# A change to a kernel

A Trainium2 kernel in raw Bass. Each change is traced through the code before it is run; then its result is given, and at the end why.

## The inputs

From the reference program:

~~~python
kernel_name = 'mk_metaformer_d1_conv_nchw128_r2_545e35'
_drawn_inputs = setup_inputs
def setup_inputs(seed: int=0):
    np.random.seed(seed)
    _w = jnp.asarray
    def _rec_inputs():
        import jax
        import jax.numpy as jnp
        _gk = jax.random.key(seed)
        x = -0.000125 + 0.9999 * jax.random.normal(jax.random.fold_in(_gk, 1), (4, 64, 128, 128), jnp.float32)
        return x
    x = _rec_inputs()
    def _L0_conv_setup():
        import jax, jax.numpy as jnp
        import numpy as np
        def _conv1x1(x, W, b):
            return jnp.einsum('oc,bchw->bohw', W, x) + b[None, :, None, None]
        key = jax.random.key(seed)
        ks = jax.random.split(key, 9)
        B, Cin, H, W = (4, 64, 128, 128)
        Ck, Cv = (64, 64)
        s = 0.02
        return {'x': jax.random.normal(ks[0], (B, Cin, H, W), dtype=jnp.float32), 'Wk': jax.random.normal(ks[1], (Ck, Cin), dtype=jnp.float32) * s, 'bk': jax.random.normal(ks[2], (Ck,), dtype=jnp.float32) * s, 'Wq': jax.random.normal(ks[3], (Ck, Cin), dtype=jnp.float32) * s, 'bq': jax.random.normal(ks[4], (Ck,), dtype=jnp.float32) * s, 'Wv': jax.random.normal(ks[5], (Cv, Cin), dtype=jnp.float32) * s, 'bv': jax.random.normal(ks[6], (Cv,), dtype=jnp.float32) * s, 'Wr': jax.random.normal(ks[7], (Cin, Cv), dtype=jnp.float32) * s, 'br': jax.random.normal(ks[8], (Cin,), dtype=jnp.float32) * s, 'head_count': 8}
    _L0_conv_all = _L0_conv_setup()
    _L0_conv_in = {k: v for k, v in _L0_conv_all.items() if k in ('Wk', 'bk', 'Wq', 'bq', 'Wv', 'bv', 'Wr', 'br')}
    del _L0_conv_all
    def _L0_ffn_setup():
        import jax, jax.numpy as jnp
        import numpy as np
        B, N, D, C, E, K = (8, 4096, 64, 64, 8, 2)
        key = jax.random.key(seed)
        k0, k1, k2 = jax.random.split(key, 3)
        x = jax.random.normal(k0, (B, N, D), dtype=jnp.float32)
        router_w = jax.random.normal(k1, (D, E), dtype=jnp.float32) * 0.05
        router_b = jnp.zeros((E,), dtype=jnp.float32)
        expert_w = jax.random.normal(k2, (E, D, C), dtype=jnp.float32) * (1.0 / np.sqrt(D))
        expert_b = jnp.zeros((E, C), dtype=jnp.float32)
        return {'x': x, 'router_w': router_w, 'router_b': router_b, 'expert_w': expert_w, 'expert_b': expert_b}
    _L0_ffn_all = _L0_ffn_setup()
    _L0_ffn_in = {k: v for k, v in _L0_ffn_all.items() if k in ('router_w', 'router_b', 'expert_w', 'expert_b')}
    del _L0_ffn_all
    return {'x': x, 'L0_conv_Wk': _L0_conv_in['Wk'], 'L0_conv_bk': _L0_conv_in['bk'], 'L0_conv_Wq': _L0_conv_in['Wq'], 'L0_conv_bq': _L0_conv_in['bq'], 'L0_conv_Wv': _L0_conv_in['Wv'], 'L0_conv_bv': _L0_conv_in['bv'], 'L0_conv_Wr': _L0_conv_in['Wr'], 'L0_conv_br': _L0_conv_in['br'], 'L0_ffn_router_w': _L0_ffn_in['router_w'], 'L0_ffn_router_b': _L0_ffn_in['router_b'], 'L0_ffn_expert_w': _L0_ffn_in['expert_w'], 'L0_ffn_expert_b': _L0_ffn_in['expert_b']}
def setup_inputs(seed=0):
    import zlib
    import numpy as np
    out = dict(_drawn_inputs(seed))
    spreads = {'L0_ffn_router_b': (0.0, 0.1), 'L0_ffn_expert_b': (0.0, 0.295)}
    factors = {'L0_conv_br': 3.255}
    for name, (base, spread) in spreads.items():
        noise = np.random.default_rng([zlib.crc32(name.encode()), seed]).standard_normal(out[name].shape)
        drawn = base * np.exp(spread * noise) if base else spread * noise
        out[name] = jnp.asarray(drawn.astype(out[name].dtype))
    for name, factor in factors.items():
        out[name] = (out[name] * factor).astype(out[name].dtype)
    return out
~~~

## The kernel

This version passes the check below. Parts that the changes do not touch are left out, as marked.

~~~python
from contextlib import ExitStack
import numpy as np
import concourse.bass as bass
from concourse import mybir
ALU = mybir.AluOpType
ACT = mybir.ActivationFunctionType
AX_X = mybir.AxisListType.X
F32 = mybir.dt.float32
F16 = mybir.dt.float16
BF16 = mybir.dt.bfloat16
P = 128
BATCH, C, HW = 4, 64, 128 * 128
HEADS = 8
E = 8
S = 2
NT = 512
NJ = NT // P
TPB = HW // (S * NT)
TILES = BATCH * TPB
GR = NJ * S
SE = S * E
CHUNKS = E // 2 * S
KIND = 8
LO = 2.0 ** -11
EPS_CONV, EPS_FFN = 1e-6, 1e-5
BIG = 1e30
QUAD = 4
QUADS = TPB // QUAD
QJ, QG = QUAD * NJ, QUAD * GR
PAIRS = E // 2
AHEAD_STEPS = 6
AHEAD = 2
NLG = SE + S
def constants():
    eye = np.eye(P, dtype=np.float32)
    half = np.arange(P) // C
    same = (half[:, None] == half[None, :]).astype(np.float32)
    centre = eye - same / C
    ch = np.arange(P) % C
    heads = (ch[:, None] // (C // HEADS) == ch[None, :] // (C // HEADS)).astype(np.float32)
    both = (ch[:, None] == ch[None, :]).astype(np.float32)
# ... lines 42 to 50 left out
    bias_rows = np.zeros((P, P), np.float32)
# ... lines 52 to 62 left out
def metaformer_block(nc, x, Wk, bk, Wq, bq, Wv, bv, Wr, br, router_w, router_b, expert_w, expert_b,
# ... lines 64 to 66 left out
    with ExitStack() as ctx:
        def sb(name, shape, dt=F32):
            return ctx.enter_context(nc.sbuf_tensor(name, shape, dt))
        def sem(name):
            return ctx.enter_context(nc.semaphore(name))
        widths = [P, P, P, P, 3, E, S, P, P]
        k32 = sb("k32", [P, sum(widths)])
        eye, centre, same_half, same_head, part_scale, first_wins, half_mean, bias_rows, add_halves = (
            k32[:, sum(widths[:i]):sum(widths[:i + 1])] for i in range(len(widths)))
        same_head, bias_rows = same_head[0:C, :], bias_rows[0:SE, :]
        sel = sb("sel", [P, CHUNKS, P], F16)
        eye16 = sb("eye16", [P, P], F16)
        w_nat = sb("w_nat", [P, 4, P])
        w_cen = sb("w_cen", [P, 3, P])
# ... lines 81 to 85 left out
        bk_row = sb("bk_row", [1, 4, C])
        bk_part = sb("bk_part", [1, 2, C], BF16)
        bk_rows = sb("bk_rows", [P, NT // C, C], BF16)
# ... lines 89 to 94 left out
        rw_nat = sb("rw_nat", [P, P])
        turn_route = sb("turn_route", [P, P + NLG])
        ew_nat = sb("ew_nat", [P, E // 2, C])
        ew = sb("ew", [P, E // 2, C])
        eb_in = sb("eb_in", [SE, P])
        eb_nat = sb("eb_nat", [P, P])
        eb_left = sb("eb_left", [P, 2, P])
        eb_part = sb("eb_part", [P, 3, P], BF16)
        eb_rows = sb("eb_rows", [P, P], BF16)
# ... lines 104 to 136 left out
        bank = [ctx.enter_context(nc.psum_tensor(f"bank{i}", [P, NT], F32)) for i in range(8)]
        bA, bB, bC, bD, bE, bF, bG, bH = bank
        attn_bank = [bB, bD]
        gb_bank = [[bC, bE], [bF, bG]]
        out_bank = [bH, bA]
        identity_in = sem("identity_in")
        const_in = sem("const_in")
        cleared = sem("cleared")
        keys_in = sem("keys_in")
        weights_in = sem("weights_in")
        weights_by_pool = sem("weights_by_pool")
        set_dve = sem("set_dve")
        set_pe = sem("set_pe")
        x_in = [sem(f"x_in{i}") for i in range(2)]
        x_again_in = [sem(f"x_again_in{i}") for i in range(QUAD)]
        xT_ready = sem("xT_ready")
        xT_copied = sem("xT_copied")
        xT_squared = sem("xT_squared")
        stat_own = sem("stat_own")
        norm_own = sem("norm_own")
        dev_root = sem("dev_root")
        norm_done = sem("norm_done")
        xn_ready = sem("xn_ready")
        xn_copied = sem("xn_copied")
        k_ready = sem("k_ready")
        k_done = sem("k_done")
# ... lines 163 to 186 left out
        z_dve = sem("z_dve")
        z_pool = sem("z_pool")
        prod_done = sem("prod_done")
        out_done = sem("out_done")
        stored = [sem(f"stored{i}") for i in range(2)]
        credit = {norm_done: 2, sum_done: 2, q_ready: 2, routed: 4, x1_kept: 2, x1_done: 2, ssq_done: 2,
                  half_summed: 2, quarter_summed: 2, out_done: 2, grows_done: 2, xT_squared: 1,
                  xn_copied: 1, k_done: 1, q_done: 1, x1_squared: 1, lg_copied: 1, gT_ready: 1,
                  stored[0]: 16, stored[1]: 16, z_dve: PAIRS, gb_copied: PAIRS, z_pool: PAIRS, prod_done: CHUNKS,
                  gb_ready[0]: 2 * PAIRS, low_done: 2}
        credit = {s.name: n for s, n in credit.items()}
        N_FIN_PE, N_FIN_DVE, N_STAT, N_DEV, N_GATE = 4, 6, 9, 7, 20
        N_SET_KQ, N_SET_V, N_SET_KEYS, N_SET_DVE = 11, 14, 23, 38
        N_KEYS_IN, N_LOADS, N_POOL_LOADS = S * 2 + 1, S * 2 + 2, S * 4 + 1
        def done(eng, signal, n, more=0):
            eng.wait_ge(signal, n + (more + credit.get(signal.name, 0)))
        def give_credit(eng, *signals):
            for s in signals:
                eng.sem_inc(s, credit[s.name])
        z_done = [z_dve, z_pool]
        gates_read = [z_dve, gb_copied]
        block = ctx.enter_context(nc.Block())
        @block.sync
        def _(sp):
            def load_x(b, i, u):
                for s in range(S):
                    sp.dma_start(xin[C * s:C * s + C, u, :], x_t[b, s, :, i, :]).then_inc(x_in[u], 16)
            def load_again(b, i, k):
                for s in range(S):
                    sp.dma_start(x_again[C * s:C * s + C, k, :], x_t[b, s, :, i, :]).then_inc(x_again_in[k], 16)
            def spread(i, u):
                for s in range(S):
                    for d in range(2):
                        sp.dma_start(x1d[C * d:C * d + C, u, s, :],
                                     kept[C * s:C * s + C, bass.ds(i * NT, NT)]).then_inc(x1d_in[u], 16)
            def store(b, i, u):
                for s in range(S):
                    sp.dma_start(o_t[b, s, :, i, :], osb[C * s:C * s + C, u, :]).then_inc(stored[u], 16)
            give_credit(sp, *stored)
            sp.dma_start(k32[:, :], const32).then_inc(identity_in, 16)
            for u in range(2):
                load_x(0, u, u)
            sp.wait_ge(cleared, 1)
            for s in range(S):
                rows = slice(C * s, C * s + C)
                sp.dma_start(w_nat[rows, 0, rows], Wk).then_inc(keys_in, 16)
                sp.dma_start(w_nat[rows, 1, rows], Wq).then_inc(keys_in, 16)
            sp.dma_start(bk_row[0:1, 0, :], bk.rearrange("(a c) -> a c", a=1)).then_inc(keys_in, 16)
            for s in range(S):
                rows = slice(C * s, C * s + C)
                sp.dma_start(bq_col[rows, :], bq.rearrange("(c a) -> c a", a=1)).then_inc(weights_in, 16)
                sp.dma_start(br_col[rows, :], br.rearrange("(c a) -> c a", a=1)).then_inc(weights_in, 16)
            sp.dma_start(bv_row[:, :], bv.rearrange("(a c) -> a c", a=1).to_broadcast([P, C])).then_inc(weights_in, 16)
            sp.dma_start(rb_row[:, :], router_b.rearrange("(a c) -> a c", a=1).to_broadcast([P, E])
                         ).then_inc(weights_in, 16)
            sp.dma_start(sel[:, :, :].rearrange("p a b -> p (a b)"), const_sel).then_inc(const_in, 16)
            sp.dma_start(eye16[:, :], const_eye).then_inc(const_in, 16)
            def batch(b, has_next):
                with sp.Fori(0, TPB // 2 - 2) as pair:
                    i = 2 * pair + 2
                    for u in range(2):
                        done(sp, xT_ready, b * TPB + i + u + 1)
                        load_x(b, i + u + 2, u)
                for k in range(QUAD):
                    load_again(b, k, k)
                with sp.Fori(0, QUADS - 1) as q:
                    for k in range(QUAD):
                        done(sp, x1_done, b * TPB + q * QUAD + k + 1)
                        load_again(b, q * QUAD + k + QUAD, k)
                done(sp, x1_kept, b * TPB + 2)
                for u in range(2):
                    spread(u, u)
                done(sp, x1_kept, b * TPB + TPB)
                if has_next:
                    for u in range(2):
                        load_x(b + 1, u, u)
                with sp.Fori(0, TPB // 2 - 1) as pair:
                    i = 2 * pair
                    for u in range(2):
                        t = b * TPB + i + u
                        for s in range(S):
                            done(sp, z_done[s], t * PAIRS + PAIRS)
                        spread(i + u + 2, u)
                        done(sp, out_done, t + 1)
                        store(b, i + u, u)
                for u in range(2):
                    if has_next:
                        done(sp, xT_ready, b * TPB + TPB + u + 1)
                        load_x(b + 1, u + 2, u)
                    done(sp, out_done, b * TPB + TPB - 1 + u)
                    store(b, TPB - 2 + u, u)
# ... lines 278 to 285 left out
        def over_experts(a):
            return a.unsqueeze(2).to_broadcast([P, QG, E])
        def by_half(a):
            return a.rearrange("p (a s) e -> p a s e", s=S)
        def of_channels(a):
            return a.rearrange("p (g c) -> p g c", c=C)
        part_tiles = [slice(0, QUAD), slice(QUAD, 2 * QUAD), slice(2 * QUAD, TPB)]
        PARTS = len(part_tiles)
        def part_groups(part):
            return slice(part_tiles[part].start * GR, part_tiles[part].stop * GR)
        def gT_kinds(k0, copies):
            return gT[:, :, k0 * SE:(k0 + copies) * SE].rearrange("p a (k r) -> p a k r", k=copies)
        def gate_copies(kind, copies):
            return g2[:, :, kind, :].unsqueeze(2).to_broadcast([P, QJ, copies, SE])
        @block.gpsimd
        def _(pool):
            for tile in (w_nat, rw_nat, eb_in):
                pool.memset(tile[:], 0.0).then_inc(cleared, 1)
            give_credit(pool, z_pool, half_summed, quarter_summed)
            pool.wait_ge(cleared, 3)
            for s in range(S):
                rows = slice(C * s, C * s + C)
                pool.dma_start(w_nat[0:C, 2, rows], Wv).then_inc(weights_by_pool, 16)
                pool.dma_start(rw_nat[rows, E * s:E * s + E], router_w).then_inc(weights_by_pool, 16)
                pool.dma_start(ew_nat[rows, :, :], expert_w.rearrange("(p a) d c -> a d p c", a=2)[s]
                               ).then_inc(weights_by_pool, 16)
                pool.dma_start(eb_in[E * s:E * s + E, rows], expert_b).then_inc(weights_by_pool, 16)
            pool.dma_start(w_nat[0:C, 3, 0:C], Wr).then_inc(weights_by_pool, 16)
            def products(b, i, u):
                t = b * TPB + i + u
                pool.wait_ge(x1d_in[u], b * (32 * TPB) + i * 32 + 64)
                for j in range(PAIRS):
                    c = j * S + 1
                    done(pool, gb_copied, t * PAIRS + j + 1)
                    done(pool, prod_done, t * CHUNKS, c + 1 - CHUNKS)
                    pool.tensor_tensor(z[:, c, :], gbs[:, j, :], x1d[:, u, 1, :], ALU.mult).then_inc(z_pool, 1)
            with pool.Fori(0, BATCH) as b:
                with pool.Fori(0, TPB // 2) as pair:
                    for u in range(2):
                        t = b * TPB + 2 * pair + u
                        done(pool, x1_squared, t + 1)
                        done(pool, quarter_summed, t, -1)
                        pool.tensor_tensor(sq_half[:, u], of_channels(sq[:, u, :])[:, :, 0:C // 2],
                                           of_channels(sq[:, u, :])[:, :, C // 2:C], ALU.add).then_inc(half_summed, 1)
                        done(pool, half_summed, t + 1)
                        done(pool, ssq_done, t, -1)
                        pool.tensor_tensor(sq_quarter[:, u], sq_half[:, u, :, 0:C // 4],
                                           sq_half[:, u, :, C // 4:C // 2], ALU.add).then_inc(quarter_summed, 1)
                with pool.Fori(0, TPB // 2) as pair:
                    for u in range(2):
                        products(b, 2 * pair, u)
        @block.scalar
        def _(act):
            give_credit(act, x1_kept, grows_done, gb_copied, xT_squared, xn_copied, k_done, q_done, x1_squared,
                        low_done)
            def take_x(t, u):
                act.wait_ge(xT_ready, t + 1)
                done(act, norm_done, t, -1)
                nc.scalar.copy(xT[:, u, :], bD[:, :]).then_inc(xT_copied, 1)
                nc.scalar.activation(sq[:, u, :], bD[:, :], ACT.Square, scale=C ** -0.5).then_inc(xT_squared, 1)
            def root(t):
                act.wait_ge(stat_own, t * N_STAT + 6)
                nc.scalar.activation(stat[:, 6, :], stat[:, 3, :], ACT.Sqrt).then_inc(norm_own, 1)
            def take_xn(t, u):
                act.wait_ge(xn_ready, t + 1)
                done(act, q_ready, t, -1)
                nc.scalar.copy(xn[:, u, :], bB[:, :]).then_inc(xn_copied, 1)
            def batch(b, has_next):
                t0 = b * TPB
                def take_keys(t, u):
                    act.wait_ge(k_ready, t + 1)
                    done(act, sum_done, t, -1)
                    nc.scalar.activation(keys[:, u, :], bC[:, :], ACT.Relu).then_inc(k_done, 1)
                def take_queries(i, u):
                    done(act, q_ready, t0 + i + u + 1)
                    nc.scalar.activation(kept[:, bass.ds((i + u) * NT, NT)], bH[:, :], ACT.Relu,
                                         bias=bq_col[:, 0:1]).then_inc(q_done, 1)
# ... lines 363 to 390 left out
                def dev_roots(part):
                    g = part_groups(part)
                    n = PARTS * b + part
                    act.wait_ge(dev_done, n * N_DEV + 4)
                    nc.scalar.activation(bstat[:, 4, g], bstat[:, 0, g], ACT.Sqrt).then_inc(dev_root, 1)
                def exponent(q):
                    n = b * QUADS + q
                    act.wait_ge(gate_dve, n * N_GATE + 9)
                    nc.scalar.activation(gex[:, :, :], gd[:, 0], ACT.Exp).then_inc(exp_done, 1)
                    nc.scalar.activation(gstat[:, 5, :], gstat[:, 2, :], ACT.Exp).then_inc(exp_done, 1)
                def high(q):
                    n = b * QUADS + q
                    act.wait_ge(gate_dve, n * N_GATE + 19)
                    done(act, gT_ready, n * (QUAD // 2))
                    for kind, k0, copies in ((0, 0, 1), (1, 2, 3)):
                        nc.scalar.copy(gT_kinds(k0, copies), gate_copies(kind, copies)).then_inc(high_done, 1)
                def low(q):
                    n = b * QUADS + q
                    act.wait_ge(gate_dve, n * N_GATE + 20)
                    for kind, k0, copies in ((0, 1, 1), (1, 5, 3)):
                        nc.scalar.activation(gT_kinds(k0, copies), gate_copies(kind, copies), ACT.Copy,
                                             scale=1.0 / LO).then_inc(low_done, 1)
                def gate_rows(h, u):
                    t = t0 + h * 2 + u
                    done(act, gT_ready, b * (TPB // 2) + h + 1)
                    done(act, gb_ready[0], t * PAIRS, -PAIRS)
                    nc.scalar.copy(grows[:, u, :], bB[:, u * (NT // 2):(u + 1) * (NT // 2)].bitcast(F16)
                                   ).then_inc(grows_done, 1)
                def copy_gates(t, *js):
                    for j in js:
                        act.wait_ge(gb_ready[1], t * PAIRS + j + 1)
                        done(act, z_pool, t * PAIRS, j + 1 - PAIRS)
                        nc.scalar.copy(gbs[:, j, :], gb_bank[1][j % 2][:, :]).then_inc(gb_copied, 1)
# ... lines 424 to 437 left out
                nc.scalar.activation(table_out[:, :], bq_col[:, :], ACT.Exp, scale=0.0)
                def pair_of_tiles(h, first=lambda: None, second=lambda: None, third=lambda: None,
                                  fourth=lambda: None):
                    t = t0 + h * 2
# ... lines 442 to 462 left out
                    take_x(n + 1, 1)
                    copy_gates(t, 2, 3)
                    copy_gates(t + 1, 0)
                    root(n + 1)
                    copy_gates(t + 1, 1, 2)
                    take_xn(n, 0)
                    copy_gates(t + 1, 3)
            take_x(0, 0)
            root(0)
            take_x(1, 1)
            take_xn(0, 0)
            root(1)
            act.wait_ge(weights_in, 16 * N_LOADS)
            with act.Fori(0, BATCH - 1) as b:
                batch(b, True)
            batch(BATCH - 1, False)
        @block.vector
        def _(dve):
            n_set = [0]
            def then(ins, wait=True):
                n_set[0] += 1
                ins.then_inc(set_dve, 1)
                if wait:
                    dve.wait_ge(set_dve, n_set[0])
            def newton(out, root, variance, work):
                return [lambda: dve.scalar_tensor_tensor(work[0], root, -0.5, root, ALU.mult, ALU.mult),
                        lambda: dve.tensor_tensor(work[1], work[0], variance, ALU.mult),
                        lambda: dve.scalar_tensor_tensor(out, work[1], 1.5, root, ALU.add, ALU.mult)]
            def sum_x(t, u):
                own = t * N_STAT
                dve.wait_ge(xT_copied, t + 1)
                dve.tensor_reduce(stat[:, 0, :], xT[:, u, :].rearrange("p (g c) -> p g c", c=C),
                                  AX_X, ALU.add).then_inc(stat_own, 1)
                dve.wait_ge(stat_own, own + 1)
                dve.scalar_tensor_tensor(stat[:, 1, :], stat[:, 0, :], 1.0 / C ** 2, stat[:, 0, :],
                                         ALU.mult, ALU.mult).then_inc(stat_own, 1)
            def vary_x(t, u):
                own = t * N_STAT
                done(dve, xT_squared, t + 1)
                dve.tensor_reduce(stat[:, 2, :], sq[:, u, :].rearrange("p (g c) -> p g c", c=C),
                                  AX_X, ALU.add).then_inc(stat_own, 1)
                dve.wait_ge(stat_own, own + 3)
                dve.tensor_tensor(stat[:, 3, :], stat[:, 2, :], stat[:, 1, :], ALU.subtract).then_inc(stat_own, 1)
                dve.wait_ge(stat_own, own + 4)
                dve.tensor_scalar(stat[:, 4, :], stat[:, 3, :], 0.0, EPS_CONV, ALU.max, ALU.add).then_inc(stat_own, 1)
                dve.wait_ge(stat_own, own + 5)
                dve.reciprocal(stat[:, 3, :], stat[:, 4, :]).then_inc(stat_own, 1)
            def measure_x(t, u):
                sum_x(t, u)
                vary_x(t, u)
            def normalise(t, u):
# ... lines 514 to 518 left out
                        dve.wait_ge(stat_own, own + 6 + k)
                    step().then_inc(stat_own, 1)
                dve.wait_ge(stat_own, own + N_STAT)
                done(dve, sum_done, t, -1)
                dve.tensor_tensor(xnT[:, u, :, 0:P].rearrange("p j (s c) -> p j s c", s=S),
                                  xT[:, u, :].rearrange("p (j s c) -> p j s c", j=NJ, s=S),
                                  stat[:, 5, :].rearrange("p (j s) -> p j s", s=S).unsqueeze(3)
                                  .to_broadcast([P, NJ, S, C]), ALU.mult).then_inc(norm_done, 1)
            give_credit(dve, norm_done, x1_done, ssq_done, out_done, z_dve, lg_copied)
            then(dve.memset(ones16[:, :], 1.0), False)
            then(dve.memset(zeros16[:, :], 0.0), False)
            then(dve.memset(bk_rows[:, :, :], 0.0), False)
            then(dve.memset(xnT[:, :, :, :], 1.0), False)
            then(dve.memset(att[:, :], 0.0))
            for u in range(2):
                measure_x(u, u)
                normalise(u, u)
            dve.wait_ge(identity_in, 16)
            def less_mean(k, rows, width):
                then(dve.tensor_reduce(w_mean[0:rows, k:k + 1], w_nat[0:rows, k, 0:width], AX_X, ALU.add))
                then(dve.tensor_scalar(w_mean[0:rows, k:k + 1], w_mean[0:rows, k:k + 1], -1.0 / C, None, ALU.mult))
                if k < 2:
                    then(dve.scalar_tensor_tensor(w_cen[:, k, :], same_half, w_mean[:, k:k + 1], w_nat[:, k, :],
                                                  ALU.mult, ALU.add))
                else:
                    then(dve.tensor_scalar(w_cen[0:C, k, :], w_nat[0:C, k, :], w_mean[0:C, k:k + 1], None, ALU.add))
            dve.wait_ge(keys_in, 16 * N_KEYS_IN)
            less_mean(0, P, P)
            less_mean(1, P, P)
            assert n_set[0] == N_SET_KQ
            dve.wait_ge(weights_in, 16 * N_LOADS)
            dve.wait_ge(weights_by_pool, 16 * N_POOL_LOADS)
            less_mean(2, C, C)
            assert n_set[0] == N_SET_V
            then(dve.tensor_copy(bk_part[0:1, 0, :], bk_row[0:1, 0, :]))
            then(dve.tensor_tensor(bk_row[0:1, 1, :], bk_row[0:1, 0, :], bk_part[0:1, 0, :], ALU.subtract))
            then(dve.tensor_copy(bk_part[0:1, 1, :], bk_row[0:1, 1, :]))
            then(dve.tensor_tensor(bk_row[0:1, 2, :], bk_row[0:1, 1, :], bk_part[0:1, 1, :], ALU.subtract))
            for k in range(3):
                then(dve.tensor_copy(bk_rows[32 * k:32 * k + 1, :, :],
                                     bk_row[0:1, k, :].unsqueeze(1).to_broadcast([1, NT // C, C])), False)
            dve.wait_ge(set_pe, 1)
            then(dve.tensor_copy(wk_bd[:, :], bH[:, 0:P]), False)
            then(dve.tensor_copy(wq_bd[:, :], bH[:, P:2 * P]))
            assert n_set[0] == N_SET_KEYS
            dve.wait_ge(set_pe, 2)
            then(dve.tensor_copy(wvT[:, :], bG[:, 0:C]), False)
            then(dve.tensor_copy(wrT[0:C, :], bG[0:C, C:P]), False)
            then(dve.tensor_copy(ew[:, :, :].rearrange("p a c -> p (a c)"), bF[:, 0:E // 2 * C]), False)
            then(dve.tensor_copy(turn_route[:, 0:P], eye), False)
            then(dve.tensor_copy(turn_route[:, P:P + SE], bA[:, P:P + SE]), False)
            then(dve.tensor_copy(turn_route[:, P + SE:P + NLG], half_mean), False)
            then(dve.tensor_copy(eb_nat[:, :], bA[:, 0:P]))
            then(dve.tensor_copy(eb_part[:, 0, :], eb_nat[:, :]))
            then(dve.tensor_tensor(eb_left[:, 0, :], eb_nat[:, :], eb_part[:, 0, :], ALU.subtract))
            then(dve.tensor_copy(eb_part[:, 1, :], eb_left[:, 0, :]))
            then(dve.tensor_tensor(eb_left[:, 1, :], eb_left[:, 0, :], eb_part[:, 1, :], ALU.subtract))
            then(dve.tensor_copy(eb_part[:, 2, :], eb_left[:, 1, :]))
            then(dve.tensor_scalar(eb_left[:, 0, :], eb_part[:, 0, :], part_scale[:, 0:1], None, ALU.mult))
            then(dve.scalar_tensor_tensor(eb_left[:, 1, :], eb_part[:, 1, :], part_scale[:, 1:2],
                                          eb_left[:, 0, :], ALU.mult, ALU.add))
            then(dve.scalar_tensor_tensor(eb_rows[:, :], eb_part[:, 2, :], part_scale[:, 2:3],
                                          eb_left[:, 1, :], ALU.mult, ALU.add))
            assert n_set[0] == N_SET_DVE
            def batch(b, has_next):
                t0 = b * TPB
                with dve.Fori(0, TPB // 2 - 1) as pair:
                    for u in range(2):
                        t = t0 + 2 * pair + u + 2
                        measure_x(t, u)
                        normalise(t, u)
                dve_f, pe_f = b * N_FIN_DVE, b * N_FIN_PE
                done(dve, sum_done, t0 + TPB)
                dve.tensor_copy(s_sb[:, :], bE[:, 0:P + 1]).then_inc(fin_dve, 1)
                dve.wait_ge(fin_pe, pe_f + 1)
                dve.tensor_tensor(sT_sb[:, :], bF[:, 0:P], same_half, ALU.mult).then_inc(fin_dve, 1)
                dve.wait_ge(fin_pe, pe_f + 2)
                dve.scalar_tensor_tensor(ctx_sb[:, :], bv_row[:, :], s_sb[:, P:P + 1], bG[:, 0:C],
                                         ALU.mult, ALU.add).then_inc(fin_dve, 1)
                dve.wait_ge(fin_pe, pe_f + 3)
                dve.tensor_tensor(ctxT_sb[:, :], bF[0:C, 0:P], same_head, ALU.mult).then_inc(fin_dve, 1)
                dve.wait_ge(fin_pe, pe_f + 4)
                dve.tensor_copy(att[0:C, 0:C], bG[0:C, 0:C]).then_inc(fin_dve, 1)
                dve.tensor_copy(att[C:P, C:P], bG[C:P, 0:C]).then_inc(fin_dve, 1)
                def residual(i):
                    t, u, k = t0 + i, i % 2, i % QUAD
                    dve.wait_ge(attn_ready, t + 1)
                    dve.wait_ge(x_again_in[k], b * (32 * QUADS) + (i // QUAD * 32 + 32))
                    done(dve, routed, 2 * t, -2)
                    done(dve, x1_kept, t, -1)
                    dve.scalar_tensor_tensor(x1[:, u, :], attn_bank[u][:, :], br_col[:, 0:1], x_again[:, k, :],
                                             ALU.add, ALU.add).then_inc(x1_done, 1)
                def measure(t, i, u, *between):
                    for step in between[0:1]:
                        step()
                    done(dve, quarter_summed, t + 1)
                    dve.tensor_reduce(ssq[:, i + u, :], sq_quarter[:, u], AX_X, ALU.add).then_inc(ssq_done, 1)
                    for step in between[1:]:
                        step()
# ... lines 618 to 623 left out
                    def step(fn):
                        def run():
                            if k[0] == 4:
                                dve.wait_ge(dev_root, n + 1)
                            elif k[0]:
                                dve.wait_ge(dev_done, n * N_DEV + k[0])
                            else:
                                done(dve, ssq_done, t0 + tiles.stop)
                                done(dve, lg_copied, t0 + tiles.stop)
                            k[0] += 1
                            fn().then_inc(dev_done, 1)
                        return run
# ... lines 636 to 652 left out
                    def step(fn):
                        def run():
                            if k[0]:
                                dve.wait_ge(gate_dve, own + k[0])
                            k[0] += 1
                            fn().then_inc(gate_dve, 1)
                        return run
                    def choose():
                        dve.wait_ge(exp_done, n * 2 + 2)
                        return dve.tensor_tensor(gl[:, :, :], gex[:, :, :], gk[:, 0], ALU.mult)
                    def gate():
                        done(dve, low_done, n * 2)
                        return dve.tensor_tensor(kinds[:, :, 1], by_half(gl[:, :, :]),
                                                 by_half(over_experts(gstat[:, 4, :])), ALU.mult)
                    def left():
                        dve.wait_ge(high_done, n * 2 + 2)
                        return dve.tensor_tensor(g2[:, :, :, :], g2[:, :, :, :],
                                                 gT[:, :, :].rearrange("p a (k r) -> p a k r", r=SE)[:, :, 0:3:2, :],
                                                 ALU.subtract)
                    def scale():
                        dve.wait_ge(dev_done, (PARTS * b + part) * N_DEV + N_DEV)
                        return dve.tensor_tensor(by_half(gl[:, :, :]),
                                                 lg[:, bass.ds(q * QJ, QJ), 0:SE]
                                                 .rearrange("p a (s e) -> p a s e", s=S), over_dev, ALU.mult)
                    def tied(j):
                        return lambda: dve.scalar_tensor_tensor(gk[:, j], gd[:, j], 0.0, first, ALU.is_ge, ALU.mult)
                    def lowest(j):
                        return lambda: dve.tensor_reduce(gstat[:, 1, :], gk[:, j], AX_X, ALU.max)
                    def mask(j):
                        return lambda: dve.tensor_tensor(gk[:, j], gk[:, j], over_experts(gstat[:, 1, :]),
                                                         ALU.is_equal)
# ... lines 684 to 703 left out
                def product(h, u, j, *between):
                    t = t0 + h * 2 + u
                    if j == 0:
                        dve.wait_ge(x1d_in[u], b * (32 * TPB) + h * 64 + 64)
                    c = j * S
                    done(dve, gb_ready[0], t * PAIRS + j + 1)
                    done(dve, prod_done, t * CHUNKS, c + 1 - CHUNKS)
                    dve.tensor_tensor(z[:, c, :], gb_bank[0][j % 2][:, :], x1d[:, u, 0, :],
                                      ALU.mult).then_inc(z_dve, 1)
                    for step in between:
                        step()
                def result(h, u, *between):
                    t = t0 + h * 2 + u
                    done(dve, prod_done, t * CHUNKS + CHUNKS)
                    done(dve, stored[u], b * (16 * TPB) + h * 32)
                    dve.tensor_tensor(osb[:, u, :], out_bank[u][:, :], kept[:, bass.ds(h * (2 * NT) + u * NT, NT)],
                                      ALU.add).then_inc(out_done, 1)
                    for step in between:
                        step()
                def rest_of_tile(h, u, steps):
                    product(h, u, 2, *steps[0])
                    product(h, u, 3, *steps[1])
                    product(h + u, 1 - u, 0, *steps[2])
                    result(h, u, *steps[3])
                    product(h + u, 1 - u, 1, *steps[4])
# ... lines 729 to 749 left out
                def quad(q, now, ahead):
                    g = [now[0:1], now[1:2], now[2:3], [], now[3:4]]
                    rest_of_tile(2 * q, 0, g)
                    g = [now[4:5], now[5:7], now[7:8], now[8:9], now[9:10]]
                    rest_of_tile(2 * q, 1, g)
                    g = [now[10:12], now[12:13], now[13:14], [], []]
                    rest_of_tile(2 * q + 1, 0, g)
                    g = [ahead[0:1], ahead[1:3], ahead[3:4], ahead[4:5], ahead[5:6]]
                    rest_of_tile(2 * q + 1, 1, g)
# ... lines 759 to 762 left out
                def next_x(fn, u):
                    return [lambda: fn(n + u, u)] if has_next else []
# ... lines 765 to 774 left out
        def _(pe):
            give_credit(pe, sum_done, q_ready, routed, prod_done, gT_ready, gb_ready[0])
            def turn_x(b, h, u):
                pe.wait_ge(x_in[u], b * (16 * TPB) + h * 32 + 32)
                done(pe, xT_squared, b * TPB + h * 2 + u)
                for j in range(NJ):
                    ins = pe.transpose(bD[:, j * P:(j + 1) * P], xin[:, u, j * P:(j + 1) * P], eye)
                ins.then_inc(xT_ready, 1)
            def turn_back(t, u):
                done(pe, norm_done, t + 1)
                done(pe, xn_copied, t)
                for j in range(NJ):
                    ins = pe.transpose(bB[:, j * P:(j + 1) * P], xnT[:, u, j, 0:P], eye)
                ins.then_inc(xn_ready, 1)
            def batch(b, has_next):
                t0 = b * TPB
                def make_keys(t, u):
                    done(pe, xn_copied, t + 1)
                    done(pe, k_done, t)
                    pe.matmul(bC[:, :], ones16[:, :], bk_rows[:, :, :].rearrange("p g c -> p (g c)"),
                              start=True, stop=False, skip_group_check=True)
                    for j in range(NJ):
                        ins = pe.matmul(bC[:, j * P:(j + 1) * P], xn[:, u, j * P:(j + 1) * P], wk_bd[:, :],
                                        start=False, stop=(j == NJ - 1), skip_group_check=True)
                    ins.then_inc(k_ready, 1)
                def make_queries(t, u):
                    done(pe, q_done, t)
                    pe.matmul(bH[:, :], wq_bd[:, :], xn[:, u, :], start=True, stop=True).then_inc(q_ready, 1)
                def sums(t, u, last):
                    done(pe, k_done, t + 1)
                    for j in range(NJ):
                        ins = pe.matmul(bE[:, 0:P + 1], keys[:, u, j * P:(j + 1) * P], xnT[:, u, j, :],
                                        start=False, stop=(last and j == NJ - 1), skip_group_check=True)
                    ins.then_inc(sum_done, 1)
                done(pe, out_done, t0, -1)
                pe.matmul(bE[:, 0:P + 1], ones16[:, :], zeros16[:, :], start=True, stop=False, skip_group_check=True)
# ... lines 811 to 817 left out
                        turn_back(t + 1, 1 - u)
                        sums(t, u, False)
                t = t0 + TPB - 2
                make_keys(t, 0)
                turn_back(t + 1, 1)
                sums(t, 0, False)
                make_keys(t + 1, 1)
                make_queries(t, 0)
                sums(t + 1, 1, True)
                make_queries(t + 1, 1)
                dve_f = b * N_FIN_DVE
                pe.wait_ge(set_dve, N_SET_DVE)
                pe.wait_ge(const_in, 16 * 2)
                pe.wait_ge(fin_dve, dve_f + 1)
                pe.transpose(bF[:, 0:P], s_sb[:, 0:P], eye).then_inc(fin_pe, 1)
                pe.wait_ge(fin_dve, dve_f + 2)
                pe.matmul(bG[:, 0:C], sT_sb[:, :], wvT[:, :], start=True, stop=True).then_inc(fin_pe, 1)
                pe.wait_ge(fin_dve, dve_f + 3)
                pe.matmul(bF[0:C, 0:P], ctx_sb[:, :], add_halves, start=True, stop=True).then_inc(fin_pe, 1)
                pe.wait_ge(fin_dve, dve_f + 4)
                pe.matmul(bG[:, 0:C], ctxT_sb[:, :], wrT[0:C, :], start=True, stop=True).then_inc(fin_pe, 1)
                pe.wait_ge(fin_dve, dve_f + 6)
                def attend(t, i, u):
                    done(pe, x1_done, t, -1)
                    pe.matmul(attn_bank[u][:, :], att[:, :], kept[:, bass.ds(i * NT, NT)],
                              start=True, stop=True).then_inc(attn_ready, 1)
                def route(t, u):
                    done(pe, x1_done, t + 1)
                    done(pe, x1_squared, t)
                    done(pe, lg_copied, t)
                    for j in range(NJ):
                        half, k = (bA, bC)[j // 2], j % 2 * (P + NLG)
                        ins = pe.matmul(half[:, k:k + P + NLG], x1[:, u, j * P:(j + 1) * P], turn_route[:, :],
                                        start=True, stop=True)
                        if j % 2 == 1:
                            ins.then_inc(routed, 1)
                done(pe, q_done, t0 + TPB)
                done(pe, out_done, t0)
# ... lines 856 to 863 left out
                def turn_gates(h, odd):
                    if not odd:
                        done(pe, low_done, b * (2 * QUADS) + h + 2)
                    done(pe, grows_done, t0 + h * 2)
                    for j in range(2 * NJ):
                        ins = pe.transpose(bB[:, j * C:(j + 1) * C].bitcast(F16), gT[:, 2 * NJ * odd + j, :],
                                           eye16[:, :])
                    ins.then_inc(gT_ready, 1)
                def broadcast(t, u, j, s):
                    if s == 1 and j == 0:
                        done(pe, grows_done, t + 1)
                    done(pe, gates_read[s], t * PAIRS, j - 1)
                    pe.matmul(gb_bank[s][j % 2][:, :], sel[:, j * S + s, :], grows[:, u, :],
                              start=True, stop=True).then_inc(gb_ready[s], 1)
                def experts(h, u, has_next=True, beside={}):
# ... lines 879 to 882 left out
                    for j in range(PAIRS):
# ... lines 884 to 890 left out
                        for s in range(S):
                            done(pe, z_done[s], t * PAIRS + j + 1)
                            pe.matmul(out_bank[u][C * s:C * s + C, :], ew[:, j, :], z[:, j * S + s, :], start=False,
                                      stop=(j == PAIRS - 1), skip_group_check=True).then_inc(prod_done, 1)
                done(pe, x1_done, t0 + TPB)
                turn_gates(0, 0)
# ... lines 897 to 911 left out
                    experts(h - 1, 1, beside={1: lambda: turn_gates(h, 1), 3: lambda: turn_x(b + 1, 0, 1)})
                    experts(h, 0)
                    experts(h, 1, False, beside={1: lambda: turn_back(t0 + TPB, 0)})
                else:
                    experts(h - 1, 0)
                    experts(h - 1, 1, beside={1: lambda: turn_gates(h, 1)})
                    experts(h, 0)
                    experts(h, 1, False)
            pe.wait_ge(identity_in, 16)
            for u in range(2):
                turn_x(0, 0, u)
            turn_back(0, 0)
            pe.wait_ge(set_dve, N_SET_KQ)
            pe.transpose(bH[:, 0:P], w_cen[:, 0, :], eye)
            pe.transpose(bH[:, P:2 * P], w_cen[:, 1, :], eye).then_inc(set_pe, 1)
            pe.wait_ge(weights_in, 16 * N_LOADS)
            pe.wait_ge(weights_by_pool, 16 * N_POOL_LOADS)
            pe.wait_ge(set_dve, N_SET_V)
            pe.transpose(bG[:, 0:C], w_cen[0:C, 2, :], eye[0:C, 0:C])
            pe.transpose(bG[0:C, C:P], w_nat[0:C, 3, 0:C], eye[0:C, 0:C])
            pe.matmul(bF[:, 0:E // 2 * C], centre, ew_nat[:, :, :].rearrange("p a c -> p (a c)"), start=True, stop=True)
            pe.matmul(bA[:, 0:P], bias_rows, eb_in[:, :], start=True, stop=True)
            pe.matmul(bA[:, P:2 * P], centre, rw_nat[:, :], start=True, stop=True).then_inc(set_pe, 1)
            pe.wait_ge(set_dve, N_SET_KEYS)
            with pe.Fori(0, BATCH - 1) as b:
                batch(b, True)
            batch(BATCH - 1, False)
_INS = ['x', 'L0_conv_Wk', 'L0_conv_bk', 'L0_conv_Wq', 'L0_conv_bq', 'L0_conv_Wv', 'L0_conv_bv', 'L0_conv_Wr',
        'L0_conv_br', 'L0_ffn_router_w', 'L0_ffn_router_b', 'L0_ffn_expert_w', 'L0_ffn_expert_b']
_OUTS = [((BATCH, C, 128, 128), 'float32')]
def kernel(**inputs):
    import numpy as _np
    import concourse.bacc as _bacc
    from concourse import mybir as _mybir
    from concourse.bass_utils import run_bass_kernel_spmd as _run
# ... lines 947 to 949 left out
    for name, a in [(n, inputs[n]) for n in _INS] + list(const.items()):
        a = _np.ascontiguousarray(a)
        arrays[f"in_{name}_dram"] = a
        args.append(nc.dram_tensor(f"in_{name}_dram", a.shape, _mybir.dt.from_np(a.dtype), kind="ExternalInput").ap())
    for i, (shape, dtype) in enumerate(_OUTS):
        dt = _mybir.dt.from_np(_np.dtype(dtype))
        args.append(nc.dram_tensor(f"out_{i}_dram", shape, dt, kind="ExternalOutput").ap())
# ... lines 957 to 961 left out
~~~

## The check

Each version is built for the chip and then run in the instruction-level simulator with its race detector on. The run must end, and the outputs must be finite and agree with the reference within bounds. A version can fail by a data race, a semaphore race, a deadlock, NaN or inf, wrong values, a read of memory that it has not written, or a refusal by the build. The simulator fills memory that was never written with NaN and refuses most reads of bytes that still belong to an earlier tile.

## Change 1, to the kernel above

~~~diff
--- before.py
+++ after.py
@@ -147,6 +147,8 @@
         weights_by_pool = sem("weights_by_pool")
         set_dve = sem("set_dve")
         set_pe = sem("set_pe")
+        set_pool = sem("set_pool")
+        bias_spread = sem("bias_spread")
         x_in = [sem(f"x_in{i}") for i in range(2)]
         x_again_in = [sem(f"x_again_in{i}") for i in range(QUAD)]
         xT_ready = sem("xT_ready")
@@ -196,7 +198,8 @@
                   gb_ready[0]: 2 * PAIRS, low_done: 2}
         credit = {s.name: n for s, n in credit.items()}
         N_FIN_PE, N_FIN_DVE, N_STAT, N_DEV, N_GATE = 4, 6, 9, 7, 20
-        N_SET_KQ, N_SET_V, N_SET_KEYS, N_SET_DVE = 11, 14, 23, 38
+        N_SET_CLEAR, N_SET_KQ, N_SET_V, N_SET_KEYS, N_SET_DVE = 3, 11, 14, 16, 23
+        N_SET_BIAS, N_SET_POOL = 4, 14
         N_KEYS_IN, N_LOADS, N_POOL_LOADS = S * 2 + 1, S * 2 + 2, S * 4 + 1
         def done(eng, signal, n, more=0):
             eng.wait_ge(signal, n + (more + credit.get(signal.name, 0)))
@@ -311,6 +314,30 @@
                                ).then_inc(weights_by_pool, 16)
                 pool.dma_start(eb_in[E * s:E * s + E, rows], expert_b).then_inc(weights_by_pool, 16)
             pool.dma_start(w_nat[0:C, 3, 0:C], Wr).then_inc(weights_by_pool, 16)
+            n_set = [0]
+            def then(ins):
+                n_set[0] += 1
+                ins.then_inc(set_pool, 1)
+                pool.wait_ge(set_pool, n_set[0])
+            pool.wait_ge(keys_in, 16 * N_KEYS_IN)
+            then(pool.tensor_copy(bk_part[0:1, 0, :], bk_row[0:1, 0, :]))
+            then(pool.tensor_tensor(bk_row[0:1, 1, :], bk_row[0:1, 0, :], bk_part[0:1, 0, :], ALU.subtract))
+            then(pool.tensor_copy(bk_part[0:1, 1, :], bk_row[0:1, 1, :]))
+            then(pool.tensor_tensor(bk_row[0:1, 2, :], bk_row[0:1, 1, :], bk_part[0:1, 1, :], ALU.subtract))
+            assert n_set[0] == N_SET_BIAS
+            pool.wait_ge(identity_in, 16)
+            pool.wait_ge(set_dve, N_SET_DVE)
+            then(pool.tensor_copy(eb_part[:, 0, :], eb_nat[:, :]))
+            then(pool.tensor_tensor(eb_left[:, 0, :], eb_nat[:, :], eb_part[:, 0, :], ALU.subtract))
+            then(pool.tensor_copy(eb_part[:, 1, :], eb_left[:, 0, :]))
+            then(pool.tensor_tensor(eb_left[:, 1, :], eb_left[:, 0, :], eb_part[:, 1, :], ALU.subtract))
+            then(pool.tensor_copy(eb_part[:, 2, :], eb_left[:, 1, :]))
+            then(pool.tensor_scalar(eb_left[:, 0, :], eb_part[:, 0, :], part_scale[:, 0:1], None, ALU.mult))
+            then(pool.tensor_scalar(eb_left[:, 1, :], eb_part[:, 1, :], part_scale[:, 1:2], None, ALU.mult))
+            then(pool.tensor_tensor(eb_left[:, 0, :], eb_left[:, 0, :], eb_left[:, 1, :], ALU.add))
+            then(pool.tensor_scalar(eb_left[:, 1, :], eb_part[:, 2, :], part_scale[:, 2:3], None, ALU.mult))
+            then(pool.tensor_tensor(eb_rows[:, :], eb_left[:, 0, :], eb_left[:, 1, :], ALU.add))
+            assert n_set[0] == N_SET_POOL
             def products(b, i, u):
                 t = b * TPB + i + u
                 pool.wait_ge(x1d_in[u], b * (32 * TPB) + i * 32 + 64)
@@ -472,6 +499,11 @@
             take_x(1, 1)
             take_xn(0, 0)
             root(1)
+            act.wait_ge(set_pool, N_SET_BIAS)
+            act.wait_ge(set_dve, N_SET_CLEAR)
+            for k in range(3):
+                nc.scalar.copy(bk_rows[32 * k:32 * k + 1, :, :],
+                               bk_row[0:1, k, :].unsqueeze(1).to_broadcast([1, NT // C, C])).then_inc(bias_spread, 1)
             act.wait_ge(weights_in, 16 * N_LOADS)
             with act.Fori(0, BATCH - 1) as b:
                 batch(b, True)
@@ -528,6 +560,7 @@
             then(dve.memset(ones16[:, :], 1.0), False)
             then(dve.memset(zeros16[:, :], 0.0), False)
             then(dve.memset(bk_rows[:, :, :], 0.0), False)
+            assert n_set[0] == N_SET_CLEAR
             then(dve.memset(xnT[:, :, :, :], 1.0), False)
             then(dve.memset(att[:, :], 0.0))
             for u in range(2):
@@ -550,13 +583,6 @@
             dve.wait_ge(weights_by_pool, 16 * N_POOL_LOADS)
             less_mean(2, C, C)
             assert n_set[0] == N_SET_V
-            then(dve.tensor_copy(bk_part[0:1, 0, :], bk_row[0:1, 0, :]))
-            then(dve.tensor_tensor(bk_row[0:1, 1, :], bk_row[0:1, 0, :], bk_part[0:1, 0, :], ALU.subtract))
-            then(dve.tensor_copy(bk_part[0:1, 1, :], bk_row[0:1, 1, :]))
-            then(dve.tensor_tensor(bk_row[0:1, 2, :], bk_row[0:1, 1, :], bk_part[0:1, 1, :], ALU.subtract))
-            for k in range(3):
-                then(dve.tensor_copy(bk_rows[32 * k:32 * k + 1, :, :],
-                                     bk_row[0:1, k, :].unsqueeze(1).to_broadcast([1, NT // C, C])), False)
             dve.wait_ge(set_pe, 1)
             then(dve.tensor_copy(wk_bd[:, :], bH[:, 0:P]), False)
             then(dve.tensor_copy(wq_bd[:, :], bH[:, P:2 * P]))
@@ -569,16 +595,6 @@
             then(dve.tensor_copy(turn_route[:, P:P + SE], bA[:, P:P + SE]), False)
             then(dve.tensor_copy(turn_route[:, P + SE:P + NLG], half_mean), False)
             then(dve.tensor_copy(eb_nat[:, :], bA[:, 0:P]))
-            then(dve.tensor_copy(eb_part[:, 0, :], eb_nat[:, :]))
-            then(dve.tensor_tensor(eb_left[:, 0, :], eb_nat[:, :], eb_part[:, 0, :], ALU.subtract))
-            then(dve.tensor_copy(eb_part[:, 1, :], eb_left[:, 0, :]))
-            then(dve.tensor_tensor(eb_left[:, 1, :], eb_left[:, 0, :], eb_part[:, 1, :], ALU.subtract))
-            then(dve.tensor_copy(eb_part[:, 2, :], eb_left[:, 1, :]))
-            then(dve.tensor_scalar(eb_left[:, 0, :], eb_part[:, 0, :], part_scale[:, 0:1], None, ALU.mult))
-            then(dve.scalar_tensor_tensor(eb_left[:, 1, :], eb_part[:, 1, :], part_scale[:, 1:2],
-                                          eb_left[:, 0, :], ALU.mult, ALU.add))
-            then(dve.scalar_tensor_tensor(eb_rows[:, :], eb_part[:, 2, :], part_scale[:, 2:3],
-                                          eb_left[:, 1, :], ALU.mult, ALU.add))
             assert n_set[0] == N_SET_DVE
             def batch(b, has_next):
                 t0 = b * TPB
@@ -827,6 +843,7 @@
                 make_queries(t + 1, 1)
                 dve_f = b * N_FIN_DVE
                 pe.wait_ge(set_dve, N_SET_DVE)
+                pe.wait_ge(set_pool, N_SET_POOL)
                 pe.wait_ge(const_in, 16 * 2)
                 pe.wait_ge(fin_dve, dve_f + 1)
                 pe.transpose(bF[:, 0:P], s_sb[:, 0:P], eye).then_inc(fin_pe, 1)
@@ -921,17 +938,18 @@
             for u in range(2):
                 turn_x(0, 0, u)
             turn_back(0, 0)
+            pe.wait_ge(weights_in, 16 * N_LOADS)
+            pe.wait_ge(weights_by_pool, 16 * N_POOL_LOADS)
+            pe.transpose(bG[0:C, C:P], w_nat[0:C, 3, 0:C], eye[0:C, 0:C])
+            pe.matmul(bF[:, 0:E // 2 * C], centre, ew_nat[:, :, :].rearrange("p a c -> p (a c)"), start=True, stop=True)
+            pe.matmul(bA[:, 0:P], bias_rows, eb_in[:, :], start=True, stop=True)
+            pe.matmul(bA[:, P:2 * P], centre, rw_nat[:, :], start=True, stop=True)
             pe.wait_ge(set_dve, N_SET_KQ)
             pe.transpose(bH[:, 0:P], w_cen[:, 0, :], eye)
             pe.transpose(bH[:, P:2 * P], w_cen[:, 1, :], eye).then_inc(set_pe, 1)
-            pe.wait_ge(weights_in, 16 * N_LOADS)
-            pe.wait_ge(weights_by_pool, 16 * N_POOL_LOADS)
             pe.wait_ge(set_dve, N_SET_V)
-            pe.transpose(bG[:, 0:C], w_cen[0:C, 2, :], eye[0:C, 0:C])
-            pe.transpose(bG[0:C, C:P], w_nat[0:C, 3, 0:C], eye[0:C, 0:C])
-            pe.matmul(bF[:, 0:E // 2 * C], centre, ew_nat[:, :, :].rearrange("p a c -> p (a c)"), start=True, stop=True)
-            pe.matmul(bA[:, 0:P], bias_rows, eb_in[:, :], start=True, stop=True)
-            pe.matmul(bA[:, P:2 * P], centre, rw_nat[:, :], start=True, stop=True).then_inc(set_pe, 1)
+            pe.transpose(bG[:, 0:C], w_cen[0:C, 2, :], eye[0:C, 0:C]).then_inc(set_pe, 1)
+            pe.wait_ge(bias_spread, 3)
             pe.wait_ge(set_dve, N_SET_KEYS)
             with pe.Fori(0, BATCH - 1) as b:
                 batch(b, True)
~~~

### Trace

**Step 1. The hunks, in order.**
- Two semaphores are added: `set_pool` and `bias_spread`.
- The constants become CLEAR 3, KQ 11, V 14, KEYS 16, DVE 23, BIAS 4, POOL 14.
- GpSimd gains 14 instructions over `bk_row`, `bk_part`, `eb_part`, `eb_left`, `eb_rows`. They wait on `keys_in`, `identity_in` and `set_dve`.
- ScalarE gains two waits and three copies from `bk_row` into `bk_rows`, each incrementing `bias_spread`.
- VectorE gains one assert and loses two blocks: seven instructions on the key bias and eight on the expert bias.
- TensorE gains a wait on `set_pool` in `batch`. Its setup is reordered: one transpose and three matmuls into bG, bF, bA move ahead of the `set_dve` wait for KQ, `set_pe` 2 moves to the bG transpose, and a wait on `bias_spread` is added.

**Step 2. Do the VectorE counts agree?** `ones16` 1, `zeros16` 2, `bk_rows` 3, so the new assert holds at CLEAR. `xnT` is 4 and `att` 5. Two calls of `less_mean` with three steps each give 11, the third gives 14. `wk_bd` and `wq_bd` give 16. Then `wvT`, `wrT`, `ew`, three copies into `turn_route` and `eb_nat` give 23. All asserts hold.

**Step 3. GpSimd counts and first reads.** Four steps on the key bias give 4 and ten on the expert bias give 14, so both asserts hold. `n_set` and `then` are local to this function, so VectorE's own list is untouched.

`bk_row[0:1, 0, :]` is filled by a DMA on `keys_in`. SP issues 2·2+1 = 5 of those, and `pool.wait_ge(keys_in, 16 * N_KEYS_IN)` asks for 80, which is every increment.

`eb_nat` is written by VectorE's instruction 23, and GpSimd waits for 23. `part_scale` lies in `k32`, loaded by the one DMA of `identity_in`; GpSimd waits for its 16. No operand is in PSUM, which GpSimd could not reach: `eb_nat` is an SBUF tensor.

**Step 4. Dependent GpSimd instructions.** The Trainium skill warns that consecutive Pool instructions are not a barrier between the Q7 cores. Here `then` increments and waits after each one, with no `False` form, so every dependent pair is ordered. The operands also keep to the same partitions. Reuse of `eb_left[:, 0, :]` after step 9 of the chain is likewise sequenced.

**Step 5. Is the expert-bias arithmetic the same?** Removed: p0·s0, then p1·s1 plus that, then p2·s2 plus that, written to bf16. Added: `eb_left[0]` = p0·s0, `eb_left[1]` = p1·s1, their sum into `eb_left[0]`, then `eb_left[1]` = p2·s2, and the final sum into `eb_rows`. The old residuals in `eb_left` are dead by then: `eb_part[:, 2, :]` was copied from `eb_left[:, 1, :]` before it is overwritten. The intermediates are fp32, so the same sum results, up to rounding. The contents of `part_scale` are left out, but the formula does not depend on them.

**Step 6. ScalarE copies.** Source `bk_row[0:1, k, :]` broadcast to [1, 8, 64]; destination `bk_rows[32k:32k+1]`, start partitions 0, 32, 64, one partition each. Input and output start on different partitions, as in the removed VectorE copies, but the engine is new. The shapes match, both are SBUF and fp32 goes to bf16. No skill rule printed ties an ACTIVATE's input start to its output start.

Could the memset of `bk_rows` land after the copies? The memset is VectorE's increment 3 and ScalarE waits for 3. Only VectorE increments `set_dve`, and its queue is FIFO, so 3 cannot be met by a later instruction. Could row 2 be unwritten? It is GpSimd's step 4, and `set_pool` 4 is awaited. Row 0 came by DMA before GpSimd's own wait, so it is ordered through that.

Rounding: row 0 is now rounded by ScalarE while the residual was formed from GpSimd's `bk_part`. Both are plain fp32-to-bf16 casts; a difference in rounding mode is nowhere shown.

**Step 7. Readers of `bk_rows`.** `make_keys` uses it as the moving operand over all 128 partitions. TensorE waits for `bias_spread` 3, all three copies, and `set_dve` 16, which covers the zeroed remainder. Both precede the loop, so no later trip needs them again.

**Step 8. Readers of `eb_rows`.** The matmul that uses it is among the lines of `experts` left out. Every `experts` call sits after `pe.wait_ge(set_pool, N_SET_POOL)` in `batch`, since the wait stands at the attention stage and experts come later. `set_pool` is never cleared, so trips b = 1, 2, 3 pass at once. `ew` and `turn_route` remain covered by `set_dve` 23.

**Step 9. TensorE reorder: operands.** The moved instructions read `w_nat[0:C, 3, 0:C]`, `ew_nat`, `eb_in`, `rw_nat`: nine GpSimd loads, and `weights_by_pool` 144 is waited for just ahead of them. The zeroed parts of `rw_nat` and `eb_in` precede those loads by `pool.wait_ge(cleared, 3)`. `centre`, `eye` and `bias_rows` come from `identity_in`, waited for at the top. None reads VectorE output, so losing the KQ wait in front costs nothing.

**Step 10. TensorE reorder: banks.** Before this point `turn_x` writes bD and `turn_back` writes bB. bA, bF, bG have no user yet. bG now takes the `Wr` transpose in columns 64..127 first, then the `w_cen` transpose in columns 0..63. A second start flag clears bits, not data, by the Trainium skill's PSUM page, and nothing accumulates there.

VectorE reads bG, bF and bA only after `set_pe` 2. That increment is on the last of these instructions, and matmuls finish in program order, so it covers the earlier four. While VectorE reads bH after `set_pe` 1, TensorE writes bG only: different banks.

**Step 11. The early start at 16.** TensorE enters `batch` while VectorE is still at 17..23 reading bG, bF, bA. Up to `pe.wait_ge(set_dve, N_SET_DVE)` the printed lines use bE, bC, bB, bH, and bD through `turn_x`; lines 811 to 817 are left out. bH was read out by 15 and 16, so the first `make_queries` is safe. `route` into bA and `bF[:, 0:P]` come after 23.

**Step 12. Is there a cycle of waits?** GpSimd's first four steps need `keys_in`, which SP issues after `cleared` 1. ScalarE then needs `set_pool` 4, reached after `root(1)`; VectorE's `normalise(1)` needs only that root, already issued. TensorE's `bias_spread` wait therefore resolves, and the `turn_back(0, 0)` that ScalarE's `take_xn` needs comes earlier on TensorE.

VectorE at 11 meets TensorE's KQ wait, 14 meets V, and `set_pe` 1 and 2 return. VectorE reaches 23 without GpSimd, GpSimd then reaches 14, TensorE passes. ScalarE, VectorE and TensorE need nothing more of GpSimd before that; its credits were given earlier.

**Step 13. Weighing.** No fault was found. The riskiest new access is ScalarE's write into `bk_rows` and TensorE's read of it; `act.wait_ge(set_dve, N_SET_CLEAR)` closes the first and `pe.wait_ge(bias_spread, 3)` the second. What remains open is whether the builder takes GpSimd's `tensor_scalar` with a pointer scalar and mixed bf16 and fp32 operands; nothing printed forbids it. The forecast is that the version passes.

Verdict before the run: it passes the check (chance of passing: 90 in 100).

### Result

The version passed the check.

## Why change 1 passed

A near version failed with a data race:

~~~text
RaceCondition: Serialization hazard (Pool instruction with Q7 core 0 writing SBUF partitions 32-47 then Pool instruction with Q7 core 2 writing SBUF partitions 32-47): the earlier instruction is Pool instruction #23 and engine Pool is only synchronized with Pool instructions through #21 when the current instruction issues; two Q7 cores both reading, or both writing, the same 16 SBUF partitions at the same time can corrupt data and hang the Pool engine (seen on trn2 hardware). Make the Pool engine wait for the earlier instruction's completion before it issues the current one.
Earlier instruction:
[cut]
~~~

From that version to this one (the hunks that bear on the fault; 3 others are left out):

~~~diff
--- before.py
+++ after.py
@@ -315,18 +316,13 @@
             pool.dma_start(w_nat[0:C, 3, 0:C], Wr).then_inc(weights_by_pool, 16)
             n_set = [0]
-            def then(ins, wait=True):
+            def then(ins):
                 n_set[0] += 1
                 ins.then_inc(set_pool, 1)
-                if wait:
-                    pool.wait_ge(set_pool, n_set[0])
+                pool.wait_ge(set_pool, n_set[0])
             pool.wait_ge(keys_in, 16 * N_KEYS_IN)
-            pool.wait_ge(set_dve, N_SET_CLEAR)
             then(pool.tensor_copy(bk_part[0:1, 0, :], bk_row[0:1, 0, :]))
             then(pool.tensor_tensor(bk_row[0:1, 1, :], bk_row[0:1, 0, :], bk_part[0:1, 0, :], ALU.subtract))
             then(pool.tensor_copy(bk_part[0:1, 1, :], bk_row[0:1, 1, :]))
             then(pool.tensor_tensor(bk_row[0:1, 2, :], bk_row[0:1, 1, :], bk_part[0:1, 1, :], ALU.subtract))
-            for k in range(3):
-                then(pool.tensor_copy(bk_rows[32 * k:32 * k + 1, :, :],
-                                     bk_row[0:1, k, :].unsqueeze(1).to_broadcast([1, NT // C, C])), False)
             assert n_set[0] == N_SET_BIAS
             pool.wait_ge(identity_in, 16)
@@ -504,4 +500,9 @@
             take_xn(0, 0)
             root(1)
+            act.wait_ge(set_pool, N_SET_BIAS)
+            act.wait_ge(set_dve, N_SET_CLEAR)
+            for k in range(3):
+                nc.scalar.copy(bk_rows[32 * k:32 * k + 1, :, :],
+                               bk_row[0:1, k, :].unsqueeze(1).to_broadcast([1, NT // C, C])).then_inc(bias_spread, 1)
             act.wait_ge(weights_in, 16 * N_LOADS)
             with act.Fori(0, BATCH - 1) as b:
~~~

The place most easily broken is GpSimd work on differing start partitions. By the settled rule, the Q7 cores of a Pool compute instruction count from the operand's start partition.

In the near version GpSimd copied into `bk_rows[32 * k:32 * k + 1, :, :]` with `False`, so without a wait. The copy with k = 1 starts at partition 32, so core 0 writes there. The later instruction is likely `then(pool.tensor_copy(eb_part[:, 0, :], eb_nat[:, :]))`, which starts at 0, so core 2 writes partitions 32-47. The message names no operands. Its numbers fit: sync reaches #21, likely the fourth bias step, and #23 is then the copy with k = 1. The waits between, on `identity_in` and `set_dve`, do not cover it: the message has Pool synchronized only through #21 when the later instruction issues.

In this version `nc.scalar.copy(bk_rows[32 * k:32 * k + 1, :, :],` puts them on ScalarE. Every new GpSimd instruction starts at partition 0, and `pool.wait_ge(set_pool, n_set[0])` follows each. The new engine's order is kept by `act.wait_ge(set_pool, N_SET_BIAS)`, `act.wait_ge(set_dve, N_SET_CLEAR)` and `pe.wait_ge(bias_spread, 3)`. The message supplies the serialization rule.

The trace in hindsight. The forecast was right. Step 4 decided it: `then` has "no `False` form", so each new GpSimd instruction is waited for. It did not raise the rule that cores count from the start partition, which makes the near version fail.

Step 6, "Input and output start on different partitions", is false for k = 0, where both start at partition 0. Step 12, "needs only that root", is false: `normalise` also has `done(dve, sum_done, t, -1)`, value 2 at t = 1, met by TensorE's credit. Step 12, "VectorE reaches 23 without GpSimd", is also false as written: `dve.wait_ge(weights_by_pool, 16 * N_POOL_LOADS)` needs GpSimd's nine loads, and only the new GpSimd steps are not needed. Step 9 miscounts: the moved instructions read the data of seven of the nine GpSimd loads, since the other two bring `Wv`; the wait for 144 covers all nine.

The pass settles step 13's doubt about GpSimd's `tensor_scalar` for build and simulator, and step 6's ScalarE copies and rounding within the check's bounds; the chip was not run. Step 5 on `part_scale` and steps 8 and 11 rested partly on left-out lines.

To carry over. When setup work moves to GpSimd, compare the start partitions of neighbouring Pool compute instructions: where they differ and touch the same 16 partitions through different cores, check that a completion wait stands between them, even if they share no bytes.
